# A change to a kernel

A Trainium2 kernel in Tile for eight cores. Each change is traced through the code before it is run; then its result is given, and at the end why.

## The inputs

From the reference program:

~~~python
kernel_name = 'mk_xattn_ffn_d1_seqx_r2_a49de9'
~~~

The reference program's inputs, by name, type and shape, before any split over the cores:

~~~text
x: bfloat16 [2, 2048, 512]
ctx_768: bfloat16 [2, 77, 384]
L0_xattn_Wq: bfloat16 [512, 512]
L0_xattn_Wk: bfloat16 [384, 512]
L0_xattn_Wv: bfloat16 [384, 512]
L0_xattn_Wo: bfloat16 [512, 512]
L0_xattn_bo: bfloat16 [512]
L0_ffn_gate_w: bfloat16 [8, 512]
L0_ffn_w1: bfloat16 [8, 512, 2048]
L0_ffn_w2: bfloat16 [8, 2048, 512]
~~~

## The kernel

This version passes the check below.

~~~python
import numpy as np
import ml_dtypes
import concourse.bass as bass
from concourse import mybir
from concourse.libnrt import (
    PhysicalAddress,
    get_dma_mask_from_physical,
    logical_to_physical_core_id,
    physical_to_logical_core_id,
)
DT = mybir.dt
BF = DT.bfloat16
F32 = DT.float32
I32 = DT.int32
I16 = DT.int16
U32 = DT.uint32
ACT = mybir.ActivationFunctionType
OP = mybir.AluOpType
AX = mybir.AxisListType
ALL8 = ("core_a", "core_b", "hbm")
G = [list(range(8))]
NB, T, D, H, DH, NE, F, NK, CK = 2, 2048, 512, 8, 64, 8, 2048, 77, 384
K = 512
EPS = 1e-5
BIG = 4096.0
STEPS = [2.0**18, 2.0**13, 2.0**8, 2.0**3, 1.0]
def input_shard_spec():
    return {
        "x": (None, ALL8, None),
        "L0_ffn_w1": (ALL8, None, None),
        "L0_ffn_w2": (ALL8, None, None),
    }
def _const_bf():
    p = np.arange(128)
    tri = (p[:, None] < p[None, :]).astype(np.float64) - 1.0
    ones = np.ones((128, 128))
    iota = np.tile(p[None, :].astype(np.float64), (128, 1))
    sel = np.zeros((128, H, NK))
    for h in range(H):
        sel[h, h, :] = -1.0
    vals = np.zeros((128, 16, 2))
    vals[:, :, 0] = np.arange(16)[None, :]
    vals[:, :, 1] = p[:, None]
    parts = [tri, ones, iota, vals.reshape(128, -1)]
    offs = np.cumsum([0] + [q.shape[1] for q in parts])
    bf = ml_dtypes.bfloat16
    return np.eye(128).astype(bf), sel[:8].reshape(8, -1).astype(bf), np.concatenate(parts, 1).astype(bf), [int(o) for o in offs]
def _const_f32():
    rows = []
    for r, s in enumerate(STEPS):
        rows.append(np.arange(32) * s)
    for r, s in enumerate(STEPS):
        rows.append(np.full(32, s))
    rows.append((np.arange(32, dtype=np.int32) * (int(STEPS[0]) << 7)).view(np.float32))
    for r, s in enumerate(STEPS):
        rows.append(np.arange(32) * s - 0.5)
    return np.tile(np.concatenate(rows)[None, :], (128, 1)).astype(np.float32)
def drain(g, n=10**6):
    for _ in range(n):
        if next(g, StopIteration) is StopIteration:
            return False
    return True
def kernel(tc, ins, outs):
    nc = tc.nc
    x, ctx, out = ins["x"], ins["ctx_768"], outs[0]
    id_np, sel_np, cb_np, co = _const_bf()
    cf_np = _const_f32()
    id_d = nc.inline_tensor(id_np, name="idbf")
    sel_d = nc.inline_tensor(sel_np, name="selbf")
    cb_d = nc.inline_tensor(cb_np, name="cbf")
    fold_np = (np.arange(240)[None, :] == 112 + (np.arange(128) % 16)[:, None]).astype(ml_dtypes.bfloat16)
    fold_d = nc.inline_tensor(fold_np, name="foldbf")
    cf_d = nc.inline_tensor(cf_np, name="cf32")
    agd = [nc.dram_tensor(f"agd{b}", [T, D], BF) for b in range(NB)]
    cuts = [[(0, 256), (256, 512)], [(0, 256), (256, 384), (384, 512)]]
    dns = [[nc.dram_tensor(f"dns{b}{h}", [T, c1 - c0], BF) for h, (c0, c1) in enumerate(cuts[b])] for b in range(NB)]
    ET = mybir.EngineType
    with (
        tc.sbuf_pool(name="cst", bufs=1) as cst,
        tc.sbuf_pool(name="wk", bufs=2) as wk,
        tc.psum_pool(name="pb", bufs=5) as pb,
        tc.psum_pool(name="pt", bufs=2) as pt,
        tc.psum_pool(name="ps", bufs=1) as ps,
        tc.manual_schedule(engines={ET.PE, ET.DVE, ET.Activation, ET.Pool, ET.SP}),
    ):
        V_, A_, P_, G_ = nc.vector, nc.scalar, nc.tensor, nc.gpsimd
        identt = cst.tile([128, 128], BF, name="identt")
        selt = cst.tile([128, H * NK], BF, name="selt")
        cb = cst.tile([128, cb_np.shape[1]], BF, name="cb")
        cf = cst.tile([128, cf_np.shape[1]], F32, name="cf")
        xt = cst.tile([128, NB, 2, D], BF, name="xt")
        ctx_t = cst.tile([NK, NB, CK], BF, name="ctx_t")
        wts = cst.tile([128, 16, D], BF, name="wts")
        wq, wkk, wv, wo = wts[:, 0:4], wts[:, 4:7], wts[:, 7:10], wts[:, 10:14]
        bo = cst.tile([128, D], BF, name="bo")
        fold = cst.tile([128, 240], BF, name="fold")
        gw = cst.tile([NE, D], BF, name="gw")
        w1 = cst.tile([128, 4, F], BF, name="w1")
        w2 = cst.tile([128, 16, D], BF, name="w2")
        zt = cst.tile([128, 2, D], BF, name="zt")
        warm = cst.tile([128, 512], BF, name="warm")
        pid = nc.sync.partition_id()
        ident = identt[:]
        tri = cb[:, co[0] : co[1]]
        ones = cb[:, co[1] : co[2]]
        iota = cb[:, co[2] : co[3]]
        vals = cb[:, co[3] : co[4]].rearrange("p (c v) -> p c v", v=2)
        sel = selt[:].rearrange("p (h j) -> p h j", h=H)
        iot = [cf[:, r * 32 : (r + 1) * 32] for r in range(5)]
        first = cf[:, 320:352]
        ioth = [cf[:, 352 + r * 32 : 352 + (r + 1) * 32] for r in range(5)]
        mhalf = cst.tile([128, 2], F32, name="mhalf")
        mxz = cst.tile([128, NB, 2, 128], BF, name="mxz")
        row1 = cst.tile([128, 128], BF, name="row1")
        V_.memset(warm[:], 0.0)
        V_.memset(bo[:], 0.0)
        V_.memset(row1[:], 0.0)
        V_.memset(row1[0:1, :], 1.0)
        V_.memset(mxz[:], 0.0)
        G_.memset(selt[:], 0.0)
        G_.memset(mhalf[:], -0.5)
        kbd = cst.tile([128, NB, 4, 2 * NK], BF, name="kbd")
        v1 = cst.tile([NK, NB, H, DH + 1], BF, name="v1")
        ebase = cst.tile([128, 2, NE], F32, name="ebase")
        G_.memset(kbd[:], 0.0)
        G_.memset(v1[:, :, :, DH : DH + 1], 1.0)
        G_.memset(ebase[:], float(np.e))
        nhalf = cst.tile([128, 128], BF, name="nhalf")
        G_.memset(nhalf[:], -0.5)
        for t in range(2):
            nc.scalar.dma_start(out=xt[:, 0, t], in_=x[0, t * 128 : (t + 1) * 128, :])
        nc.scalar.dma_start(out=identt[:], in_=id_d[:, :])
        nc.sync.dma_start(out=wkk, in_=ins["L0_xattn_Wk"][:, :].rearrange("(t p) f -> p t f", p=128))
        nc.sync.dma_start(out=ctx_t[:], in_=ctx[:, :, :].rearrange("b j c -> j b c"))
        nc.sync.dma_start(out=wq, in_=ins["L0_xattn_Wq"][:, :].rearrange("(t p) f -> p t f", p=128))
        nc.scalar.dma_start(out=selt[0:8], in_=sel_d[:, :])
        nc.sync.dma_start(out=bo[0:1], in_=ins["L0_xattn_bo"][:].unsqueeze(0))
        nc.sync.dma_start(out=wv, in_=ins["L0_xattn_Wv"][:, :].rearrange("(t p) f -> p t f", p=128))
        nc.sync.dma_start(out=gw[:], in_=ins["L0_ffn_gate_w"][:, :])
        nc.sync.dma_start(out=xt[:, 1], in_=x[1].rearrange("(t p) d -> p t d", p=128))
        nc.sync.dma_start(out=wo, in_=ins["L0_xattn_Wo"][:, :].rearrange("(t p) f -> p t f", p=128))
        nc.sync.dma_start(out=cb[:], in_=cb_d[:, :])
        nc.sync.dma_start(out=cf[:], in_=cf_d[:, :])
        for q in range(4):
            nc.sync.dma_start(out=w1[:, q], in_=ins["L0_ffn_w1"][0, q * 128 : (q + 1) * 128, :])
        def warmup(n, pool=None, tag="big"):
            pw = (pool or pb).tile([128, 512], F32, name="pw", tag=tag)
            for _ in range(n):
                P_.matmul(pw[:], lhsT=warm[:, 0:128], rhs=warm[:], start=True, stop=True)
        ctxT = cst.tile([128, 3, NB, NK], BF, name="ctxT")
        def ctx_transposes():
            for b in range(NB):
                p_t = pb.tile([128, 3, 128], BF, name="p_t", tag="big")
                for t in range(3):
                    P_.transpose(p_t[:, t, :NK], ctx_t[:, b, t * 128 : (t + 1) * 128], ident[:NK, :NK])
                A_.copy(ctxT[:, :, b], p_t[:, :, :NK])
        def k_proj():
            for g in range(2):
                pk = (ps if g else pb).tile([128, 2, NB, NK], F32, name="pk", tag="s" if g else "big")
                for i in range(2):
                    for t in range(3):
                        P_.matmul(
                            pk[:, i].rearrange("p b j -> p (b j)"),
                            lhsT=wkk[:, t, (2 * g + i) * 128 : (2 * g + i + 1) * 128],
                            rhs=ctxT[:, t].rearrange("p b j -> p (b j)"),
                            start=t == 0,
                            stop=t == 2,
                        )
                views = [
                    (cp, kbd[lo : lo + 64, :, 2 * g : 2 * g + 2, c : c + NK].rearrange("p b i j -> p i b j"), pk[lo : lo + 64])
                    for cp, lo, c in ((vcp, 0, 0), (acp, 64, NK))
                ]
                for cp, dst, src in views[::-1] if g else views:
                    cp(dst, src)
        def v_proj(b, pool, tag, cp):
            pv = pool.tile([NK, H, DH], F32, name="pv", tag=tag)
            for t in range(3):
                P_.matmul(pv[:].rearrange("p h d -> p (h d)"), lhsT=ctxT[:, t, b], rhs=wv[:, t], start=t == 0, stop=t == 2)
                yield "v"
            cp(v1[:, b, :, 0:DH], pv[:])
        gwT = cst.tile([128, 4, 2, NE], BF, name="gwT")
        gc = cst.tile([NE, 2, D], BF, name="gc")
        gm = cst.tile([NE, 2], F32, name="gm")
        def gate_center():
            A_.activation(gc[:, 1], gw[:], ACT.Copy, accum_out=gm[:, 0:1])
            A_.mul(gm[:, 1:2], gm[:, 0:1], -1.0 / D)
            A_.activation(gc[:, 0], gw[:], ACT.Identity, bias=gm[:, 1:2])
        def gate_low():
            V_.scalar_tensor_tensor(gc[:, 1], gw[:], gm[:, 1:2], gc[:, 0], op0=OP.add, op1=OP.subtract)
        def gw_transposes():
            pg = ps.tile([128, 4, 2, NE], BF, name="pg", tag="s")
            for t in range(4):
                for v in range(2):
                    P_.transpose(pg[:, t, v], gc[:, v, t * 128 : (t + 1) * 128], ident[:NE, :NE])
            A_.copy(gwT[:], pg[:])
        x1 = cst.tile([128, NB, 2, D], F32, name="x1")
        def ln_stats(mv, rs, srcs):
            sts = []
            for src in srcs:
                st = wk.tile([128, 6], F32, name="st", bufs=4)
                V_.bn_stats(st[:], src)
                sts.append(st)
            yield "st"
            for i, st in enumerate(sts):
                V_.bn_aggr(mv[:, i], st[:])
            V_.tensor_scalar(rs, mv[:, :, 1], EPS, None, op0=OP.add)
            G_.tensor_tensor(rs, rs, mhalf[:, : len(sts)], op=OP.pow)
        def transpose_to(dst, src, cp):
            p_t = pt.tile([128, 4, 128], BF, name="p_t4", tag="tr")
            for t in range(4):
                P_.transpose(p_t[:, t], src[:, t * 128 : (t + 1) * 128], ident)
            cp(dst, p_t[:])
        vcp, acp = V_.tensor_copy, A_.copy
        probs, xl2 = {}, {}
        def attention(b):
            pys, sims = [], []
            def residual(t):
                py = pb.tile([128, D], F32, name="py", tag="big")
                P_.matmul(py[:], lhsT=ident, rhs=xt[:, b, t], start=True, stop=False)
                pys.append(py)
            def bias(t):
                P_.matmul(pys[t][:], lhsT=row1[:], rhs=bo[:], start=False, stop=False)
            if b == 0:
                for t in range(2):
                    residual(t)
                yield "py"
            mv = wk.tile([128, 2, 2], F32, name="mv")
            rs = wk.tile([128, 2], F32, name="rs")
            yield from ln_stats(mv[:], rs[:], [xt[:, b, 0], xt[:, b, 1]])
            yield "stats"
            xlT = wk.tile([128, 4, 256], BF, name="xlT")
            xls = []
            for t in range(2):
                xl = wk.tile([128, D], BF, name="xl")
                V_.tensor_scalar(xl[:], xt[:, b, t], mv[:, t, 0:1], rs[:, t : t + 1], op0=OP.subtract, op1=OP.mult)
                xls.append(xl)
            yield "xl"
            for t in range(2) if b == 0 else (1, 0):
                transpose_to(xlT[:, :, t * 128 : (t + 1) * 128], xls[t][:], acp if t == 1 else vcp)
                yield f"xlT{t}"
            yield "xlT"
            nm1 = wk.tile([128, 2], F32, name="nm1")
            V_.tensor_scalar(nm1[:], mv[:, :, 0], -1.0, None, op0=OP.mult)
            qT = wk.tile([128, 4, 256], BF, name="qT")
            mT = wk.tile([128, 256], BF, name="mT")
            mx = mxz[:, b]
            def qproj(i):
                pq = pb.tile([128, 256], F32, name="pq", tag="big")
                for t in range(4):
                    P_.matmul(pq[:], lhsT=wq[:, t, i * 128 : (i + 1) * 128], rhs=xlT[:, t], start=t == 0, stop=t == 3)
                acp(qT[:, i], pq[:])
            def sim(i):
                own = b == 0 and i == 3
                pe_ = (ps if own else pb).tile([NK, 2, 256], F32, name="pe_", tag="s" if own else "big")
                for a in range(2):
                    P_.matmul(pe_[:, a], lhsT=kbd[:, b, i, a * NK : (a + 1) * NK], rhs=qT[:, i], start=a == 0, stop=False)
                sims.append(pe_)
            def rowmax(t, hf):
                psm = pt.tile([128, 4, NK], F32, name="psm", tag="tr")
                for i in range(2):
                    P_.matmul(
                        psm[:, 2 * i : 2 * i + 2].rearrange("p a j -> p (a j)"),
                        lhsT=qT[:, 2 * hf + i, t * 128 : (t + 1) * 128],
                        rhs=kbd[:, b, 2 * hf + i],
                        start=True,
                        stop=True,
                    )
                V_.tensor_reduce(mx[:, t, 4 * hf : 4 * hf + 4], psm[:], axis=AX.X, op=OP.max)
            for i in range(4):
                qproj(i)
                if b == 1:
                    yield f"q{i}"
                elif i == 2:
                    rowmax(0, 0)
            if b == 0:
                rowmax(1, 0)
                sim(0)
                rowmax(0, 1)
                sim(1)
                rowmax(1, 1)
                sim(2)
                yield "mx"
            else:
                yield "q"
                for t in range(2):
                    for hf in range(2):
                        rowmax(t, hf)
                        sim(2 * t + hf)
                        yield f"mx{t}{hf}"
            def max_turn():
                p_m = pt.tile([128, 256], BF, name="p_m", tag="tr")
                for t in range(2):
                    P_.transpose(p_m[:, t * 128 : (t + 1) * 128], mx[:, t], ident)
                acp(mT[:], p_m[:])
            max_turn()
            if b == 0:
                yield "turn"
                sim(3)
            yield "mT"
            eT = []
            for i in range(4):
                for a in range(2):
                    P_.matmul(sims[i][:, a], lhsT=sel[:, 2 * i + a], rhs=mT[:], start=False, stop=a == 1)
                e = wk.tile([NK, 2, 256], BF, name="eT", bufs=4)
                A_.activation(e[:], sims[i][:], ACT.Exp, scale=DH**-0.5)
                eT.append(e)
                yield f"e{i}"
            if b == 1:
                residual(0)
                bias(0)
            yield "exp"
            aT = wk.tile([128, 4, 256], BF, name="aT", bufs=1)
            ats = {}
            def av(i):
                po = pb.tile([128, 2, 2, DH + 1], F32, name="pav", tag="big")
                for t in range(2):
                    for a in range(2):
                        P_.matmul(
                            po[:, t, a], lhsT=eT[i][:, a, t * 128 : (t + 1) * 128], rhs=v1[:, b, 2 * i + a], start=True, stop=True
                        )
                rc = wk.tile([128, 2, 2], F32, name="rc", bufs=4)
                at = wk.tile([128, 2, 2, DH], BF, name="at", bufs=4)
                V_.reciprocal(rc[:], po[:, :, :, DH])
                V_.tensor_tensor(at[:], po[:, :, :, 0:DH], rc[:].unsqueeze(3).to_broadcast([128, 2, 2, DH]), op=OP.mult)
                ats[i] = at
            def turn(i):
                p_t = pt.tile([128, 256], BF, name="p_a", tag="tr")
                for t in range(2):
                    P_.transpose(p_t[:, t * 128 : (t + 1) * 128], ats[i][:, t].rearrange("p a d -> p (a d)"), ident)
                acp(aT[:, i], p_t[:])
            def proj(i):
                for t in range(2):
                    P_.matmul(pys[t][:], lhsT=aT[:, i, t * 128 : (t + 1) * 128], rhs=wo[:, i], start=False, stop=i == 3)
            for i in range(2):
                av(i)
                if b == 0 or i == 1:
                    if b == 1:
                        residual(i)
                    bias(i)
                yield f"av{i}"
            av(2)
            yield "av2"
            turn(0)
            av(3)
            yield "av3"
            turn(1)
            proj(0)
            turn(2)
            yield "aT2"
            proj(1)
            yield "pj1"
            turn(3)
            proj(2)
            yield "aT3"
            proj(3)
            yield "wo"
            if b == 1:
                for t in range(2):
                    acp(x1[:, b, t], pys[t][:])
                yield "x1c"
            src = [x1[:, b, t] if b == 1 else pys[t][:] for t in range(2)]
            xl2[b] = wk.tile([128, 2, D], BF, name="xl2")
            xc = wk.tile([128, 2, D], BF, name="xc", bufs=1)
            mv = wk.tile([128, 2, 2], F32, name="mv2")
            nm = wk.tile([128, 2], F32, name="nm")
            rs = wk.tile([128, 2], F32, name="rs2")
            x2T = wk.tile([128, 4, 256], BF, name="x2T", bufs=1)
            sts = {}
            for t in (1, 0):
                A_.activation(xc[:, 1 - t], src[1 - t], ACT.Identity, bias=nm1[:, 1 - t : 2 - t])
                sts[t] = wk.tile([128, 6], F32, name="st", bufs=4)
                V_.bn_stats(sts[t][:], src[t])
                if b == 0:
                    yield f"st2{t}"
            yield "st2"
            def ln2_scalars():
                for t in (1, 0):
                    V_.bn_aggr(mv[:, t], sts[t][:])
                V_.tensor_scalar(rs[:], mv[:, :, 1], EPS, None, op0=OP.add)
                G_.tensor_tensor(rs[:], rs[:], mhalf[:], op=OP.pow)
                V_.tensor_scalar(nm[:], mv[:, :, 0], -1.0, None, op0=OP.mult)
            ln2_scalars()
            for t in range(2):
                transpose_to(x2T[:, :, t * 128 : (t + 1) * 128], xc[:, t], acp if t == 1 and b == 0 else vcp)
                yield f"x2T{t}"
            yield "x2T"
            psc = ps.tile([128, 2, 2, NE], F32, name="psc", tag="s")
            if b == 0:
                for t in range(2):
                    for i in range(8):
                        P_.matmul(
                            psc[:, t, 0], lhsT=x2T[:, i // 2, t * 128 : (t + 1) * 128], rhs=gwT[:, i // 2, i % 2], start=i == 0, stop=i == 7
                        )
                lg = psc[:, :, 0]
            else:
                for t in range(2):
                    for i in range(4):
                        P_.matmul(
                            psc[:, t].rearrange("p v e -> p (v e)"),
                            lhsT=x2T[:, i, t * 128 : (t + 1) * 128],
                            rhs=gwT[:, i].rearrange("p v e -> p (v e)"),
                            start=i == 0,
                            stop=i == 3,
                        )
                lgs = wk.tile([128, 2, NE], F32, name="lgs")
                lg = lgs[:]
            yield "psc"
            if b == 1:
                A_.copy(lg, psc[:, :, 0])
                V_.tensor_tensor(lg, lg, psc[:, :, 1], op=OP.add)
            def normalize():
                V_.tensor_tensor(nm[:, 1:2], nm[:, 1:2], rs[:, 1:2], op=OP.mult)
                V_.tensor_scalar(xl2[b][:, 0], src[0], nm[:, 0:1], rs[:, 0:1], op0=OP.add, op1=OP.mult)
                A_.activation(xl2[b][:, 1], src[1], ACT.Identity, bias=nm[:, 1:2], scale=rs[:, 1:2])
            if b == 1:
                normalize()
            m8 = wk.tile([128, 2], F32, name="m8")
            s8 = wk.tile([128, 2], F32, name="s8")
            e8 = wk.tile([128, 2, NE], F32, name="e8")
            pp = wk.tile([128, NE, 2], F32, name="pp")
            V_.tensor_reduce(m8[:], lg, axis=AX.X, op=OP.max, negate=True)
            if b == 0:
                V_.tensor_tensor(m8[:], m8[:], rs[:], op=OP.mult)
                for t in range(2):
                    A_.activation(
                        e8[:, t], lg[:, t], ACT.Exp, bias=m8[:, t : t + 1], scale=rs[:, t : t + 1], accum_out=s8[:, t : t + 1]
                    )
            else:
                for t in range(2):
                    V_.tensor_scalar(e8[:, t], lg[:, t], m8[:, t : t + 1], rs[:, t : t + 1], op0=OP.add, op1=OP.mult)
                G_.tensor_tensor(e8[:], ebase[:], e8[:], op=OP.pow)
                V_.tensor_reduce(s8[:], e8[:], axis=AX.X, op=OP.add)
            V_.reciprocal(s8[:], s8[:])
            V_.tensor_tensor(
                pp[:].rearrange("p e t -> p t e"), e8[:], s8[:].unsqueeze(2).to_broadcast([128, 2, NE]), op=OP.mult
            )
            probs[b] = pp
            yield "probs"
            if b == 0:
                normalize()
            for t in range(2 if b == 0 else 0):
                yield f"x1{t}"
                acp(x1[:, b, t], pys[t][:])
            yield "x1"
        V = {b: cst.tile([128, 8, 2], F32, name=f"V{b}") for b in range(NB)}
        def exchange_probs(b):
            with tc.collective(replica_groups=G, shared_outs=[V[b][:]], sems=1) as cc:
                inc = cc.remote_dma_broadcast_einops(V[b][:], probs[b][:], remote_sem=cc.sems[0], rearrange="R p S t -> S p R t")
                cc.wait_inc(cc.sems[0], inc, acquire=[V[b][:]])
        def exchange_rows(b):
            agv = agd[b][:, :].rearrange("(r t p) d -> p r t d", p=128, t=2)
            with tc.collective(replica_groups=G, shared_outs=[agv], sems=1) as cc:
                inc = cc.remote_dma_broadcast_einops(agv, xl2[b][:], remote_sem=cc.sems[0], repeat="R p t d -> S p R t d")
                cc.wait_inc(cc.sems[0], inc, acquire=[agv])
        idx, gate = {}, {}
        def topk(b):
            v = V[b][:].rearrange("p r t -> p (r t)")
            split = b == 0
            cd = 11 if split else 8
            ki = wk.tile([128, 16], I32, name="ki")
            kf = wk.tile([128, 16], F32, name="kf")
            ws = wk.tile([128, 6, 32], F32, name="ws")
            V_.tensor_copy(ws[:, 0:5], cf[:, 160:320].rearrange("p (r c) -> p r c", r=5))
            V_.memset(ws[:, 0, 0:1], 0.0)
            vv = wk.tile([128, 16, 4], BF, name="vv")
            V_.tensor_copy(vv[:, :, 0:2], vals)
            yield "prep"
            V_.tensor_scalar(ki[:], v.bitcast(I32), 7, None, op0=OP.logical_shift_right)
            df = {}
            def differences(r, lo, hi, eng=G_):
                nt = 8 if r == 4 else 32
                if lo == 0:
                    df[r] = wk.tile([128, 16, 32], F32, name=f"df{r}", bufs=1)
                eng.tensor_tensor(
                    df[r][:, lo:hi, :nt],
                    kf[:, lo:hi].unsqueeze(2).to_broadcast([128, hi - lo, nt]),
                    (ioth if split and lo else iot)[r][:, :nt].unsqueeze(1).to_broadcast([128, hi - lo, nt]),
                    op=OP.subtract,
                )
            for r in range(5):
                nt = 8 if r == 4 else 32
                cmp = wk.tile([128, 16, 32], BF, name="cmp")
                signs = split and r > 0
                if r == 0:
                    for c0 in (0, 8):
                        V_.tensor_tensor(
                            cmp[:, c0 : c0 + 8],
                            v[:, c0 : c0 + 8].unsqueeze(2).to_broadcast([128, 8, 32]),
                            first.unsqueeze(1).to_broadcast([128, 8, 32]),
                            op=OP.is_ge,
                        )
                        if c0 == 0:
                            V_.tensor_copy(kf[:], ki[:])
                            differences(1, 0, cd)
                            if not split:
                                differences(1, cd, 16)
                                for r2 in range(2, 5):
                                    differences(r2, 0, 16)
                    if split:
                        differences(1, cd, 16, V_)
                else:
                    for lo, hi in ((0, 6), (6, cd)) if split else ((0, cd),):
                        V_.tensor_scalar(cmp[:, lo:hi, :nt], df[r][:, lo:hi, :nt], ws[:, r, 0:1], None, op0=OP.is_ge)
                    if signs:
                        A_.activation(cmp[:, cd:16, :nt], df[r][:, cd:16, :nt], ACT.Sign, bias=ws[:, r, 0:1], scale=-1.0)
                    else:
                        V_.scalar_tensor_tensor(
                            cmp[:, 0:8, :nt], df[r][:, 8:16, :nt], ws[:, r, 0:1], cmp[:, 0:8, :nt], op0=OP.is_ge, op1=OP.add
                        )
                if r == 0 and not split:
                    V_.tensor_tensor(cmp[:, 0:8], cmp[:, 0:8], cmp[:, 8:16], op=OP.add)
                if r == 0:
                    V_.tensor_copy(vv[:, :, 2], v)
                    V_.tensor_tensor(vv[:, :, 3], v, vv[:, :, 2], op=OP.subtract)
                fold = not split and r in (0, 4)
                if fold:
                    V_.tensor_tensor(cmp[:, 0:4, :nt], cmp[:, 0:4, :nt], cmp[:, 4:8, :nt], op=OP.add)
                yield f"cmp{r}"
                if r == 0 and split:
                    for r2 in range(2, 5):
                        differences(r2, 0, cd)
                        differences(r2, cd, 16)
                pc = ps.tile([128, 32], F32, name="pc", tag="s")
                order = [*range(6), *range(cd, 16), *range(6, cd)] if signs else range(16 if split else 4 if fold else 8)
                for n, j in enumerate(order):
                    P_.matmul(pc[:, :nt], lhsT=nhalf[:] if signs and j >= cd else ones, rhs=cmp[:, j, :nt], start=n == 0, stop=n == len(order) - 1)
                jk = wk.tile([128, 32], F32, name="jk")
                V_.scalar_tensor_tensor(
                    jk[:, :nt],
                    pc[:, :nt],
                    float(K - 64 * (16 - cd) if signs else K),
                    ws[:, r, :nt],
                    op0=OP.is_ge,
                    op1=OP.mult,
                    accum_out=ws[:, r + 1, 0:1],
                )
            th = ws[:, 5, 0:1]
            m = wk.tile([128, 2, 16], BF, name="m")
            V_.tensor_scalar(m[:, 0], kf[:], th, None, op0=OP.is_gt)
            V_.tensor_scalar(m[:, 1], kf[:], th, None, op0=OP.is_equal)
            cs = wk.tile([128, 2, 16], BF, name="cs")
            mf = m[:].rearrange("p a c -> p (a c)")
            V_.tensor_tensor_scan(cs[:].rearrange("p a c -> p (a c)"), ones[:, :32], mf, 0.0, op0=OP.mult, op1=OP.add)
            yield "masks"
            pf = ps.tile([128, 2, 16], F32, name="pf", tag="s")
            pff = pf[:].rearrange("p a c -> p (a c)")
            P_.matmul(pff, lhsT=tri, rhs=mf, start=True, stop=False)
            P_.matmul(pff, lhsT=ones, rhs=cs[:].rearrange("p a c -> p (a c)"), start=False, stop=True)
            s2 = wk.tile([128, 2, 16], F32, name="s2")
            si = wk.tile([128, 16], I16, name="si")
            sp = wk.tile([128, 16], I16, name="sp")
            s_t = wk.tile([128, 16], I16, name="s_t")
            V_.scalar_tensor_tensor(s2[:], pf[:], -BIG, m[:], op0=OP.add, op1=OP.mult)
            V_.scalar_tensor_tensor(si[:], s2[:, 0], BIG, s2[:, 1], op0=OP.add, op1=OP.add)
            V_.tensor_scalar(s_t[:], si[:], 7, None, op0=OP.logical_shift_right)
            V_.tensor_scalar(sp[:], si[:], 127, None, op0=OP.bitwise_and)
            oht = wk.tile([128, 16, 4], BF, name="oht")
            V_.tensor_tensor(
                oht[:],
                iotm[:, 0:4, 0].unsqueeze(1).to_broadcast([128, 16, 4]),
                s_t[:].unsqueeze(2).to_broadcast([128, 16, 4]),
                op=OP.is_equal,
            )
            rh = wk.tile([128, 16, 4, 4], BF, name="rh")
            (G_ if split else V_).tensor_tensor(
                rh[:],
                oht[:].unsqueeze(2).to_broadcast([128, 16, 4, 4]),
                vv[:].unsqueeze(3).to_broadcast([128, 16, 4, 4]),
                op=OP.mult,
            )
            ohp = wk.tile([128, 128, 16], BF, name="ohp", bufs=1)
            for lo, hi in ((0, 8), (8, 12), (12, 16)):
                V_.tensor_tensor(
                    ohp[:, :, lo:hi],
                    iotm[:, :, 0 : hi - lo],
                    sp[:, lo:hi].unsqueeze(1).to_broadcast([128, 128, hi - lo]),
                    op=OP.is_equal,
                )
            yield "ohp"
            po = ps.tile([128, 4, 4], F32, name="po", tag="s")
            for c in range(16):
                P_.matmul(
                    po[:].rearrange("p v t -> p (v t)"),
                    lhsT=ohp[:, :, c],
                    rhs=rh[:, c].rearrange("p v t -> p (v t)"),
                    start=c == 0,
                    stop=c == 15,
                )
            idx[b] = wk.tile([128, 4], U32, name="idx")
            gate[b] = wk.tile([128, 4], F32, name="gate")
            for t in range(4):
                V_.tensor_scalar(
                    idx[b][:, t : t + 1], po[:, 0, t : t + 1], 128.0, po[:, 1, t : t + 1], op0=OP.mult, op1=OP.add
                )
                if b == 0:
                    yield f"idx{t}"
            os_ = wk.tile([128, 4], F32, name="os_")
            V_.tensor_copy(os_[:], po[:, 3])
            V_.tensor_tensor(gate[b][:], po[:, 2], os_[:], op=OP.add)
            yield "idx"
        iotm = cst.tile([128, 128, 8], I16, name="iotm")
        def make_iotm():
            G_.tensor_copy(iotm[:], iota.unsqueeze(2).to_broadcast([128, 128, 8]))
        xinT, xi = {}, {}
        def gather(b, ts=(0, 1, 2, 3)):
            if 0 in ts:
                xinT[b] = wk.tile([128, 4, K], BF, name="xinT")
            for t in ts:
                xi[b, t] = wk.tile([128, D], BF, name="xi", bufs=4)
                G_.indirect_dma_start(
                    out=xi[b, t][:],
                    out_offset=None,
                    in_=agd[b][:, :],
                    in_offset=bass.IndirectOffsetOnAxis(ap=idx[b][:, t : t + 1], axis=0),
                )
        def gather_T(b, t):
            transpose_to(xinT[b][:, :, t * 128 : (t + 1) * 128], xi[b, t][:], vcp)
        def ffn1_tile0(b, hT):
            for g4 in range(4):
                ph = pb.tile([128, 4, 128], F32, name="ph0", tag="big")
                for f in range(4):
                    for t in range(4):
                        P_.matmul(
                            ph[:, f],
                            lhsT=w1[:, t, (g4 * 4 + f) * 128 : (g4 * 4 + f + 1) * 128],
                            rhs=xinT[b][:, t, 0:128],
                            start=t == 0,
                            stop=t == 3,
                        )
                A_.activation(hT[:, g4 * 4 : g4 * 4 + 4, 0:128], ph[:], ACT.Gelu)
                yield "f0"
        def ffn1(b, hT, lo):
            n = K - lo
            for f in range(16):
                ph = pb.tile([128, K], F32, name="ph", tag="big")
                for t in range(4):
                    P_.matmul(ph[:, :n], lhsT=w1[:, t, f * 128 : (f + 1) * 128], rhs=xinT[b][:, t, lo:], start=t == 0, stop=t == 3)
                A_.activation(hT[:, f, lo:], ph[:, :n], ACT.Gelu)
                yield "f1"
        HD = D // 2
        scat = {}
        def scatter(b, h, t, src):
            si = G_.indirect_dma_start(
                out=dns[b][h][:, :],
                out_offset=bass.IndirectOffsetOnAxis(ap=idx[b][:, t : t + 1], axis=0),
                in_=src,
                in_offset=None,
            ).ins
            for o in scat.setdefault((b, h), []):
                tc.declare_no_dep(si, o, reason="an expert's selected tokens are distinct rows")
            scat[b, h].append(si)
        def ffn2(b, hT, h):
            c0, c1 = cuts[b][h]
            for t in range(4):
                ys = wk.tile([128, HD], BF, name="ysh", bufs=8)[:, : c1 - c0]
                p2 = pb.tile([128, c1 - c0], F32, name="p2h", tag="big")
                for f in range(16):
                    P_.matmul(p2[:], lhsT=hT[:, f, t * 128 : (t + 1) * 128], rhs=w2[:, f, c0:c1], start=f == 0, stop=f == 15)
                    if f % 4 == 3:
                        yield "f2"
                if b == 1:
                    A_.activation(ys, p2[:], ACT.Copy, scale=gate[b][:, t : t + 1])
                else:
                    V_.tensor_scalar(ys, p2[:], gate[b][:, t : t + 1], None, op0=OP.mult)
                scatter(b, h, t, ys)
        big = cst.tile([128, 8, 2, D], BF, name="a2")
        ald0 = nc.dram_tensor("ald0", [8, 128, 2, 2, D // 2], BF)
        al0 = ald0[:].rearrange("r p h t d -> p r h t d")
        al1 = wts[:].rearrange("p (r t) d -> p r t d", t=2)
        bigf = big[:].rearrange("p r t d -> p (r t d)")
        a2 = [
            [bigf[:, 16 * c0 : 16 * c1].rearrange("p (r t d) -> p r t d", r=8, t=2) for c0, c1 in cuts[b]] for b in range(NB)
        ]
        fin = cst.tile([128, 2 * D], BF, name="finh")
        fin0 = fin[:].rearrange("p (h t d) -> p h t d", h=2, t=2)
        fin1 = fin[:].rearrange("p (t d) -> p t d", t=2)
        def send_dense(cc, sems, b, h, split, done=None):
            dv = dns[b][h][:, :].rearrange("(s t p) d -> s t p d", s=8, t=2)
            if split:
                for sem, (t, q) in zip(sems, split):
                    inc = cc.remote_dma_broadcast_einops(
                        a2[b][h][q, :, t], dv[:, t, q], remote_sem=sem, local_sem=done, rearrange="R S p d -> S p R d"
                    )
                for sem, (t, q) in zip(sems, split):
                    cc.wait_inc(sem, inc, acquire=[a2[b][h][q, :, t]])
            else:
                inc = cc.remote_dma_broadcast_einops(
                    a2[b][h],
                    dns[b][h][:, :],
                    remote_sem=sems[0],
                    local_sem=done,
                    rearrange="R (S t p) d -> S p R t d",
                    sizes={"S": 8, "t": 2, "p": 128},
                )
                cc.wait_inc(sems[0], inc, acquire=[a2[b][h]])
        def send_rank0(cc, parts, done, arrivals=(), finished=(), own=True):
            for arm in tc.SwitchCoreId([ET.Pool], n=128):
                first = arm.logical - arm.logical % 8
                phys = [logical_to_physical_core_id(first + r, arm.node_id_4, trn_type="TRN2") for r in range(8)]
                pa = PhysicalAddress.from_phys(phys[0], node_id=arm.node_id_4)
                legal = [get_dma_mask_from_physical(p, phys[0]) for p in phys]
                fewest = min(bin(m).count("1") for m in legal)
                common = legal[0]
                for m in legal:
                    common &= m
                same = bin(common).count("1") == fewest
                masks = [m & ~common if same and m & ~common else m for m in legal]
                count = [bin(m).count("1") for m in masks]
                r = arm.logical % 8
                if not own:
                    count[0] = 0
                for sem, dst, src in parts if count[r] else ():
                    cc.remote_dma(
                        dst(r),
                        src,
                        remote_sem=sem,
                        local_sem=done,
                        pid=pa.pnc,
                        routing_id=pa.rid,
                        dma_engine_mask=masks[r],
                    )
                for n, src in finished if count[r] else ():
                    cc.wait_inc(done, n * count[r], acquire_for_writing=[src])
                for sem, n, acq in arrivals if r == 0 else ():
                    cc.wait_inc(sem, n * sum(count), acquire=[acq])
        def reduce_tree(b, h, ts):
            v = a2[b][h]
            for n in (4, 2, 1):
                V_.tensor_tensor(v[:, 0:n, ts], v[:, 0:n, ts], v[:, n : 2 * n, ts], op=OP.add)
            dst = fin1[:, ts, slice(*cuts[b][h])] if b == 1 else fin0[:, h, ts]
            V_.tensor_tensor(dst, v[:, 0, ts], x1[:, b, ts, slice(*cuts[b][h])], op=OP.add)
        c0, c1 = cuts[1][2]
        stacked = bigf[:, 16 * c0 : 16 * c1].rearrange("p (t g d) -> p t g d", t=2, g=8)
        def send_stacked(cc, sems, split, done):
            dv = dns[1][2][:, :].rearrange("(s t g p) d -> s t g p d", s=8, t=2, g=8)
            for sem, (t, q) in zip(sems, split):
                gs = slice(q.start // 16, q.stop // 16)
                inc = cc.remote_dma_broadcast_einops(
                    stacked[:, t, gs], dv[:, t, gs], remote_sem=sem, local_sem=done, rearrange="R S g p d -> S (R p) g d"
                )
            for sem, (t, q) in zip(sems, split):
                gs = slice(q.start // 16, q.stop // 16)
                cc.wait_inc(sem, inc, acquire=[stacked[:, t, gs]])
        def reduce_pe(t, q):
            pr = pb.tile([128, c1 - c0], F32, name="pr", tag="big")
            gs = range(q.start // 16, q.stop // 16)
            for g in gs:
                P_.matmul(pr[:], lhsT=fold[:, 112 - 16 * g : 240 - 16 * g], rhs=stacked[:, t, g], start=g == gs[0], stop=g == gs[-1])
            V_.tensor_tensor(fin1[q, t, c0:c1], pr[q], x1[q, 1, t, c0:c1], op=OP.add)
        every = slice(0, 128)
        low, high = slice(0, 64), slice(64, 128)
        def write_out(b, h, ts, last=None):
            ov = out[b].rearrange("(r t p) d -> p r t d", r=8, t=2)
            c = slice(cuts[b][h][0], cuts[b][last or h][1])
            with tc.If(pid == 0):
                for t, q in ts:
                    nc.sync.dma_start(out=ov[q, :, t, c], in_=al1[q, :, t, c] if b == 1 else al0[:, :, h, t])
        def until(g, name):
            for s in g:
                if s == name:
                    return
        a0, a1 = attention(0), attention(1)
        warmup(7)
        until(a0, "py")
        warmup(2)
        until(a0, "xl")
        ctx_transposes()
        until(a0, "xlT")
        k_proj()
        until(a0, "mx")
        gate_center()
        v0g = v_proj(0, pt, "tr", acp)
        drain(v0g, 2)
        until(a0, "turn")
        drain(v0g)
        until(a0, "mT")
        until(a1, "st")
        gate_low()
        until(a1, "stats")
        until(a0, "av3")
        until(a1, "xl")
        t0 = topk(0)
        until(t0, "prep")
        until(a0, "st21")
        until(a1, "xlT1")
        v1g = v_proj(1, pb, "big", acp)
        drain(v1g, 3)
        until(a0, "st2")
        gw_transposes()
        until(a0, "x2T0")
        until(a0, "x2T")
        warmup(1)
        until(a1, "xlT0")
        drain(v1g)
        until(a1, "xlT")
        until(a0, "psc")
        warmup(1)
        until(a0, "probs")
        make_iotm()
        G_.memset(zt[:], 0.0)
        exchange_probs(0)
        until(a1, "q")
        until(a0, "x10")
        until(t0, "cmp0")
        exchange_rows(0)
        until(t0, "cmp1")
        until(a1, "mx00")
        warmup(1, pt, "tr")
        until(a0, "x11")
        until(t0, "cmp2")
        until(a1, "mx01")
        warmup(1, pt, "tr")
        until(a0, "x1")
        until(t0, "cmp3")
        until(a1, "mx10")
        warmup(1, pt, "tr")
        until(t0, "cmp4")
        until(a1, "mx11")
        warmup(1, pt, "tr")
        until(t0, "masks")
        until(a1, "mT")
        until(t0, "ohp")
        until(a1, "exp")
        until(a1, "av0")
        until(t0, "idx0")
        gather(0, (0,))
        for t in range(1, 4):
            until(a1, f"av{t}")
            until(t0, f"idx{t}")
            gather(0, (t,))
        G_.memset(w2[:, :, 0:1], 0.0)
        nc.sync.dma_start(out=fold[:], in_=fold_d[:, :])
        for q in range(4):
            nc.sync.dma_start(out=w2[:, q * 4 : (q + 1) * 4], in_=ins["L0_ffn_w2"][0, q * 512 : (q + 1) * 512, :].rearrange("(t p) d -> p t d", p=128))
        until(a1, "aT3")
        until(t0, "idx")
        hT0 = wk.tile([128, 16, K], BF, name="hT")
        gather_T(0, 0)
        until(a1, "x1c")
        until(a1, "st2")
        f0 = ffn1_tile0(0, hT0)
        drain(f0, 1)
        gather_T(0, 1)
        drain(f0, 1)
        until(a1, "x2T0")
        gather_T(0, 2)
        drain(f0, 1)
        until(a1, "x2T")
        gather_T(0, 3)
        drain(f0)
        def zero(b):
            V_.memset(zt[:, b, 0:1], 0.0)
            for h, (c0, c1) in enumerate(cuts[b]):
                w = c1 - c0
                nc.sync.dma_start(
                    out=dns[b][h][:, :].rearrange("(p s) d -> p (s d)", p=128).rearrange("p (s d) -> p s d", d=D),
                    in_=zt[:, b].unsqueeze(1).to_broadcast([128, 16 * w // D, D]),
                )
        def other():
            yield 0.7
            until(a1, "x1")
            exchange_probs(1)
            t1 = topk(1)
            until(t1, "cmp0")
            exchange_rows(1)
            zero(0)
            yield 8.6
            waits = {"masks": 0.9, "ohp": 2.7}
            for nm in t1:
                yield waits.get(nm, 1.3)
            gather(1)
            clock["gathered"] = True
            yield 4.6
            for t in range(4):
                gather_T(1, t)
                yield 0.5
            zero(1)
        o = other()
        clock = {"now": 0.0, "due": next(o), "gathered": False}
        def drive(f, unit, n=10**6, until_gathered=False):
            while n and not (until_gathered and clock["gathered"]) and drain(f, 1):
                n -= 1
                clock["now"] += unit
                while clock["now"] >= clock["due"]:
                    clock["due"] = clock["now"] + next(o, 1e9)
        drive(ffn1(0, hT0, 128), 0.79)
        hT1 = wk.tile([128, 16, K], BF, name="hT")
        with tc.collective(replica_groups=G, shared_outs=[big[:], ald0[:]], sems=5) as cc:
            s = cc.sems
            def p2p(h, sem, **kw):
                send_rank0(cc, [(sem, lambda r: al0[:, r, h], fin0[:, h])], s[1], arrivals=[(sem, 1, al0[:, :, h])], **kw)
            drive(ffn2(0, hT0, 0), 0.525)
            f = ffn2(0, hT0, 1)
            drive(f, 0.525, 13)
            send_dense(cc, s[0:1], 0, 0, False)
            drive(f, 0.525)
            drain(o)
            send_dense(cc, s[2:3], 0, 1, False)
            f = ffn1(1, hT1, 0)
            reduce_tree(0, 0, 0)
            reduce_tree(0, 0, 1)
            p2p(0, s[3])
            write_out(0, 0, ((0, every), (1, every)))
            reduce_tree(0, 1, 0)
            reduce_tree(0, 1, 1)
            p2p(1, s[4], finished=[(2, fin[:])])
            write_out(0, 1, ((0, every), (1, every)))
            drain(f)
            drain(ffn2(1, hT1, 0))
        with tc.collective(replica_groups=G, shared_outs=[big[:], wts[:]], sems=16) as cc:
            s = cc.sems
            both = slice(0, 2)
            def part(h, t, sem, q=every):
                c = slice(*cuts[1][h])
                return sem, lambda r: al1[q, r, t, c], fin1[q, t, c]
            def landed(h, t, sem, n=1, q=every):
                return sem, n, al1[q, 1:, t, slice(*cuts[1][h])]
            f = ffn2(1, hT1, 1)
            drain(f, 12)
            send_dense(cc, s[0:2], 1, 0, ((0, every), (1, every)), done=s[2])
            drain(f)
            f = ffn2(1, hT1, 2)
            drain(f, 9)
            reduce_tree(1, 0, 0)
            send_rank0(cc, [part(0, 0, s[3])], s[4], own=False)
            drain(f, 4)
            send_dense(cc, s[5:6], 1, 1, False, done=s[2])
            drain(f)
            reduce_tree(1, 0, 1)
            send_rank0(cc, [part(0, 1, s[3])], s[4], [landed(0, both, s[3], 2)], own=False)
            acp(al1[:, 0, :, 0:256], fin1[:, :, 0:256])
            reduce_tree(1, 1, both)
            send_rank0(cc, [part(1, t, s[6]) for t in range(2)], s[4], [landed(1, both, s[6], 2)], own=False)
            acp(al1[:, 0, :, 256:384], fin1[:, :, 256:384])
            pieces = ((0, slice(0, 32)), (0, slice(32, 64)), (0, high), (1, every))
            send_stacked(cc, s[7:11], pieces, s[2])
            write_out(1, 0, ((1, every), (0, every)))
            warmup(18)
            for t, q in pieces:
                reduce_pe(t, q)
                acp(al1[q, 0, t, 384:512], fin1[q, t, 384:512])
            last = (*pieces[:3], (1, low), (1, high))
            send_rank0(
                cc,
                [part(2, t, s[11 + i], q) for i, (t, q) in enumerate(last)],
                s[4],
                [landed(2, t, s[11 + i], 1, q) for i, (t, q) in enumerate(last)],
                [(9, fin[:])],
                own=False,
            )
            write_out(1, 1, last, 2)
            cc.wait_inc(
                s[2],
                7 * G_.remote_dma_broadcast_local_sem_inc,
                acquire_for_writing=[d[:, :] for d in dns[1]],
                block_collective=True,
            )
~~~

## The check

Each version is built for the chip and then run in the instruction-level simulator with its race detector on. The run must end, and the outputs must be finite and agree with the reference within bounds. A version can fail by a data race, a semaphore race, a deadlock, NaN or inf, wrong values, a read of memory that it has not written, or a refusal by the build. The simulator fills memory that was never written with NaN and refuses most reads of bytes that still belong to an earlier tile. Tile gives a tile its slot at its first write; tiles of one tag take their slots in the order in which the code first writes them, while other ready work may be reordered; a deadlock over slots is found when the kernel is built. The race detector takes semaphore waits and drains, with what follows from them, as order. Queue order serves between TensorE's matmuls and transposes, except in the row-tile case below; on another engine it does not order a compute instruction's write after an earlier compute instruction's read, whatever the distance. It also counts as data races, when nothing orders them, two engines on one PSUM bank and 32-partition quadrant, reads included; two matmuls from different row tiles of one tiling mode into one bank and quadrant; and two Pool instructions in which different Q7 cores both read or both write the same 16 partitions, the cores being counted from each operand's start partition. A wait on an engine's compute instruction covers its earlier compute instructions. Most reads of SBUF or PSUM bytes last written under another tensor's name are refused, padding included.

## Change 1, to the kernel above

~~~diff
--- before.py
+++ after.py
@@ -713,7 +713,7 @@
                     cc.remote_dma(
                         dst(r),
                         src,
-                        remote_sem=sem,
+                        remote_sem=sem[r // 4] if isinstance(sem, tuple) else sem,
                         local_sem=done,
                         pid=pa.pnc,
                         routing_id=pa.rid,
@@ -722,7 +722,7 @@
                 for n, src in finished if count[r] else ():
                     cc.wait_inc(done, n * count[r], acquire_for_writing=[src])
                 for sem, n, acq in arrivals if r == 0 else ():
-                    cc.wait_inc(sem, n * sum(count), acquire=[acq])
+                    cc.wait_inc(sem, n(count) if callable(n) else n * sum(count), acquire=acq if isinstance(acq, list) else [acq])
         def reduce_tree(b, h, ts):
             v = a2[b][h]
             for n in (4, 2, 1):
@@ -749,12 +749,12 @@
             V_.tensor_tensor(fin1[q, t, c0:c1], pr[q], x1[q, 1, t, c0:c1], op=OP.add)
         every = slice(0, 128)
         low, high = slice(0, 64), slice(64, 128)
-        def write_out(b, h, ts, last=None):
+        def write_out(b, h, ts, last=None, rs=slice(0, 8)):
             ov = out[b].rearrange("(r t p) d -> p r t d", r=8, t=2)
             c = slice(cuts[b][h][0], cuts[b][last or h][1])
             with tc.If(pid == 0):
                 for t, q in ts:
-                    nc.sync.dma_start(out=ov[q, :, t, c], in_=al1[q, :, t, c] if b == 1 else al0[:, :, h, t])
+                    nc.sync.dma_start(out=ov[q, rs, t, c], in_=al1[q, rs, t, c] if b == 1 else al0[:, :, h, t])
         def until(g, name):
             for s in g:
                 if s == name:
@@ -907,7 +907,7 @@
             write_out(0, 1, ((0, every), (1, every)))
             drain(f)
             drain(ffn2(1, hT1, 0))
-        with tc.collective(replica_groups=G, shared_outs=[big[:], wts[:]], sems=16) as cc:
+        with tc.collective(replica_groups=G, shared_outs=[big[:], wts[:]], sems=17) as cc:
             s = cc.sems
             both = slice(0, 2)
             def part(h, t, sem, q=every):
@@ -922,19 +922,32 @@
             f = ffn2(1, hT1, 2)
             drain(f, 9)
             reduce_tree(1, 0, 0)
-            send_rank0(cc, [part(0, 0, s[3])], s[4], own=False)
+            c0_ = slice(*cuts[1][0])
+            near, far = slice(0, 4), slice(4, 8)
+            send_rank0(
+                cc,
+                [part(0, 0, (s[16], s[3]))],
+                s[4],
+                [(s[16], lambda n: sum(n[1:4]), al1[:, 1:4, 0, c0_])],
+                own=False,
+            )
+            acp(al1[:, 0, 0, 0:256], fin1[:, 0, 0:256])
+            write_out(1, 0, ((0, every),), rs=near)
             drain(f, 4)
             send_dense(cc, s[5:6], 1, 1, False, done=s[2])
             drain(f)
             reduce_tree(1, 0, 1)
-            send_rank0(cc, [part(0, 1, s[3])], s[4], [landed(0, both, s[3], 2)], own=False)
-            acp(al1[:, 0, :, 0:256], fin1[:, :, 0:256])
+            send_rank0(cc, [part(0, 1, s[3])], s[4], [
+                (s[3], lambda n: sum(n[4:]) + sum(n), [al1[:, 4:, 0, c0_], al1[:, 1:, 1, c0_]]),
+            ], own=False)
+            acp(al1[:, 0, 1, 0:256], fin1[:, 1, 0:256])
             reduce_tree(1, 1, both)
             send_rank0(cc, [part(1, t, s[6]) for t in range(2)], s[4], [landed(1, both, s[6], 2)], own=False)
             acp(al1[:, 0, :, 256:384], fin1[:, :, 256:384])
             pieces = ((0, slice(0, 32)), (0, slice(32, 64)), (0, high), (1, every))
             send_stacked(cc, s[7:11], pieces, s[2])
-            write_out(1, 0, ((1, every), (0, every)))
+            write_out(1, 0, ((1, every),))
+            write_out(1, 0, ((0, every),), rs=far)
             warmup(18)
             for t, q in pieces:
                 reduce_pe(t, q)
~~~

### Trace

1. Hunks in diff order.
 - `send_rank0`, send side: `remote_sem` may be a pair, chosen by `r // 4`.
 - `send_rank0`, arrival side: the amount may be a function of `count`, and `acq` may be a list.
 - `write_out`: a new slice `rs` on the rank dimension of `ov` and of `al1`.
 - `sems=16` becomes 17, so `s[16]` exists.
 - Block `t`=0 of half 0: `part(0, 0, (s[16], s[3]))`, a Pool wait on `s[16]`, an early `acp` into `al1[:, 0, 0, 0:256]` and an early output DMA for ranks 0 to 3.
 - Block `t`=1: a wait on `s[3]` with a new total and two acquired views; the copy shrinks to `t`=1.
 - The later `write_out(1, 0, ...)` becomes `t`=1 for all ranks plus `t`=0 for `far`.

2. Send side: who increments which semaphore? `r = arm.logical % 8`, so ranks 0..3 pick index 0 (`s[16]`) and ranks 4..7 pick index 1 (`s[3]`). With `own=False`, `count[0] = 0`, and `for ... in parts if count[r] else ()` sends nothing on rank 0. So `s[16]` on rank 0 receives from ranks 1, 2 and 3; `s[3]` receives from 4 to 7 for `t`=0, and from 1 to 7 for `t`=1, since `part(0, 1, s[3])` passes a plain semaphore. The other callers, `p2p`, `part(1, t, s[6])` and `part(2, ...)`, also pass plain ones and take the old branch.

3. Do the wait amounts equal the increments? The old wait on `s[3]` was `2 * sum(count)`: each send from rank r is worth `count[r]`. The new `s[16]` wait is `sum(n[1:4])`, exactly ranks 1..3 once. The new `s[3]` wait is `sum(n[4:]) + sum(n)`: ranks 4..7 for `t`=0 plus ranks 1..7 for `t`=1. If every count were 4, these are 12 and 16+28=44; together 56, which is 2 times 28. Both are the full totals.

4. Could different increments meet a wait? On `s[16]` there is one wait, needing every increment that semaphore ever gets in this collective. On `s[3]` there is one wait too, also for the full total. A `t`=1 send arriving before a `t`=0 send cannot release the wait early, because all 11 sends must be complete. The Trainium skill's DMA page warns that two DMAs sharing a semaphore can meet a partial threshold; neither threshold here is partial. No semaphore race follows.

5. Acquired regions against semaphores. The `s[16]` wait acquires `al1[:, 1:4, 0, c0_]`, where `c0_ = slice(0, 256)`: bytes sent by ranks 1..3, `t`=0. The `s[3]` wait acquires `al1[:, 4:, 0, c0_]` and `al1[:, 1:, 1, c0_]`. The union is ranks 1..7 for both `t`, the same as the old `landed(0, both, s[3], 2)`. No byte is missing.

6. Early output: who wrote what it reads? `write_out(1, 0, ((0, every),), rs=near)` gives `c = slice(0, 256)` and reads `al1[:, 0:4, 0, 0:256]`. Rank slot 0 comes from `acp(al1[:, 0, 0, 0:256], fin1[:, 0, 0:256])`, written just above; slots 1..3 come from the `s[16]` acquire, also above. All lines go through `wts`, the same tensor name. The read is inside `tc.If(pid == 0)`, and the arrival wait runs on `r == 0`, so the reading core is the waiting core.

7. Is the source of the early copy ready? `fin1[:, 0, 0:256]` is written by `reduce_tree(1, 0, 0)`: `dst = fin1[:, ts, slice(*cuts[b][h])]` with `ts`=0 and columns 0..256. It precedes both the send and the copy. The send and the copy only read it, so they do not conflict. `reduce_tree(1, 0, 1)` then writes `fin1[:, 1, 0:256]`, which is disjoint. The later copy `acp(al1[:, 0, 1, 0:256], fin1[:, 1, 0:256])` follows that write.

8. Does the early local write to `wts` collide with older readers or with remote writes? Earlier readers of `wts` are local matmuls of the attention and projections, traced long before. Remote writers target `al1[q, r, ...]` with r from 1 to 7 because rank 0 sends nothing; slot 0 is free of them. The race question closes at `count[0] = 0`.

9. Late output. `((1, every),)` with default `rs` reads `al1[:, 0:8, 1, 0:256]`: slot 0 by the `t`=1 copy, slots 1..7 by the `s[3]` acquire. `far` reads `al1[:, 4:8, 0, 0:256]`, covered by the same wait. Output rows: `t`=0 ranks 0..3, `t`=1 all, `t`=0 ranks 4..7; each once, no overlap. For b=0, `ov[q, rs, t, c]` with `slice(0, 8)` is the old shape, matching `al0[:, :, h, t]`.

10. Later writes while the early DMA is in flight: is anything in `al1[:, 0:4, 0, 0:256]` overwritten? The remaining sends and copies go to `t`=1 columns 0..256, or to columns 256..384 and 384..512. None touch it. A coarser overlap test would only add a wait on a DMA that does finish.

11. New Pool wait: can it close a cycle? Rank 0's Pool stops at `s[16]` before the rest of `ffn2(1, hT1, 2)` scatters and before `send_dense(cc, s[5:6], 1, 1, ...)`. It needs ranks 1..3 to issue `part(0, 0)`, which needs their `reduce_tree(1, 0, 0)`, which needs `send_dense(cc, s[0:2], 1, 0, ...)` from all ranks. Rank 0 issued that earlier in its Pool order. Up to that `part(0, 0)`, ranks 1..3 wait on nothing rank 0 does after this point. The wait ends.

12. New ACT work: `acp` now sits before the ACT evacuations of the later `ffn2(1, hT1, 2)` tiles. It waits for DVE's `reduce_tree(1, 0, 0)`, hence for the same dense sends. Those depend on half 0's `ys`, produced by earlier ACT instructions. PE may stall on `pb` slots meanwhile, but ACT resumes. SP in this stretch has only output DMAs, so its wait blocks no input.

13. `finished` bookkeeping: `(9, fin[:])` counts sends per rank on `s[4]`: 1 + 1 + 2 + 5 = 9. The split of the first arrival leaves the number of sends alone. `s[2]`'s 7 local increments come from `send_dense` and `send_stacked` and are also unaltered: 2 + 1 + 4.

14. Python names: `c0_` does not overwrite `c0`, which `reduce_pe` reads by closure as 384. The lambdas use only `n`, called as `n(count)` after `count[0] = 0` is set. `landed` still returns an integer amount and one view, so the amount takes the non-callable branch and the `isinstance` test wraps the view. `s[16]` is in range with `sems=17`. How many semaphores the collective may take is not printed; the skill gives 256 per core. Operands are legal: ACT copies bf16 SBUF to SBUF, and the DMA is a plain SBUF-to-DRAM one on SP.

15. Weighing. No fault was found. The riskiest access is the early read of `al1[:, 0:4, 0, 0:256]`, closed by `(s[16], lambda n: sum(n[1:4]), al1[:, 1:4, 0, c0_])` together with the `acp` of slot 0 before it. A residue of doubt lies in the unseen treatment of a seventeenth semaphore and of a list of acquired views. The forecast is that the version passes.

Verdict before the run: it passes the check (chance of passing: 88 in 100).

### Result

The version passed the check.

## Why change 1 passed

A near version deadlocked:

~~~text
concourse.bass_interp.DeadlockException: Deadlock detected!
 Core 0 deadlocked waiting for Sem96 (barrier_Pool_Activation_PE_DVE_SP_gather), sem=3 is_ge 4 in instruction I-6973
 Core 0 deadlocked waiting for Sem105 (collective_4_88), sem=104 is_ge 192 in instruction I-7828
~~~

From that version to this one:

~~~diff
--- before.py
+++ after.py
@@ -723,5 +723,5 @@
                     cc.wait_inc(done, n * count[r], acquire_for_writing=[src])
                 for sem, n, acq in arrivals if r == 0 else ():
-                    cc.wait_inc(sem, n(count) if callable(n) else n * sum(count), acquire=[acq])
+                    cc.wait_inc(sem, n(count) if callable(n) else n * sum(count), acquire=acq if isinstance(acq, list) else [acq])
         def reduce_tree(b, h, ts):
             v = a2[b][h]
@@ -939,6 +939,5 @@
             reduce_tree(1, 0, 1)
             send_rank0(cc, [part(0, 1, s[3])], s[4], [
-                (s[3], lambda n: sum(n[4:]) + sum(n), al1[:, 4:, 0, c0_]),
-                (s[3], lambda n: sum(n[4:]) + sum(n), al1[:, 1:, 1, c0_]),
+                (s[3], lambda n: sum(n[4:]) + sum(n), [al1[:, 4:, 0, c0_], al1[:, 1:, 1, c0_]]),
             ], own=False)
             acp(al1[:, 0, 1, 0:256], fin1[:, 1, 0:256])
~~~

The easiest place to break is the second `t`=0/`t`=1 wait. `s[3]` now serves two separate regions, `al1[:, 4:, 0, c0_]` and `al1[:, 1:, 1, c0_]`, and both need the same total, `sum(n[4:]) + sum(n)`. By the settled source facts, `cc.wait_inc` declares that a semaphore will gain a count, and every announced count must be met by the kernel's end. Two calls are therefore two gains.

The line that keeps it right is one arrival with a list, `(s[3], ..., [al1[:, 4:, 0, c0_], al1[:, 1:, 1, c0_]])`, passed through `acquire=acq if isinstance(acq, list) else [acq]`. One total is announced, and both views wait for it.

The near version made two entries, each with the full total. Its message reads `sem=104 is_ge 192`: 88 are missing. Eleven sends feed `s[3]` (4 for `t`=0, 7 for `t`=1), and 88 is 11 times 8, so likely one whole total is missing, above a base of 16 from earlier use. The barrier line with `sem=3 is_ge 4` is likely an engine held up behind that wait.

`s[16]` is announced once, with `sum(n[1:4])`, and receives just the three `near` sends. The early output reads slots 1 to 3 under that acquire and slot 0 from the `acp` just above.

On a chip. No chip run of this version is shown, and a pass in the simulator leaves that open.

The trace in hindsight. Steps 3 and 5 decided it: the `s[3]` total is announced once, equals the 11 sends, and both views hang on it. They did not name the risk that a second announcement would double the total.

Step 11 is false in "Rank 0's Pool stops at `s[16]`", as is "a Pool wait on `s[16]`" in step 1: this `cc.wait_inc` has no `block_collective=True`, so it executes nothing on Pool; later accesses to `al1[:, 1:4, 0, c0_]` wait, and the count must be met by the kernel's end. The absence of a cycle still holds. Step 6's "the arrival wait runs on `r == 0`" has the same slip: that arm only announces the count, and the early output's own read of those slots, traced after the arms join, is what waits for it.

Step 3's counts of 4 were an assumption; the near message suggests 8 per send.

The pass settles step 15's doubts about `sems=17` and the list of views.

To carry over. When one semaphore's arrivals in a collective must release several regions, check that its total is announced once with all regions in that acquire, since each further `wait_inc` adds its count to what must arrive.
